# Pacing of the sync queue's start-up loads and band moves by completion counts

A Trainium2 kernel in raw Bass, reviewed for correctness before it was run.

## The reference

~~~python
import numpy as np
import jax
import jax.numpy as jnp
def _softmax(x, axis=-1):
    return jax.nn.softmax(x, axis=axis)
def _gelu(x):
    return jax.nn.gelu(x, approximate=True)
def _silu(x):
    return jax.nn.silu(x)
def _sigmoid(x):
    return jax.nn.sigmoid(x)
def _layernorm(x, axis=-1, eps=1e-05):
    m = jnp.mean(x, axis=axis, keepdims=True)
    v = jnp.var(x, axis=axis, keepdims=True)
    return (x - m) / jnp.sqrt(v + eps)
def _scatter_add(tgt, idx, src, axis=0):
    return tgt.at[idx].add(src)
def _segment_sum(src, seg, n):
    return jax.ops.segment_sum(src, seg, n)
kernel_name = 'mk_conv_preact_d2_conv_nchw32_r2_99e93e'
def setup_inputs(seed: int=0):
    np.random.seed(seed)
    _w = jnp.asarray
    def _rec_inputs():
        import jax
        import jax.numpy as jnp
        _gk = jax.random.key(seed)
        x = -0.000125 + 0.9999 * jax.random.normal(jax.random.fold_in(_gk, 1), (16, 32, 128, 128), jnp.float32)
        return x
    x = _rec_inputs()
    def _L0_conv_setup():
        import jax, jax.numpy as jnp
        import numpy as np
        STRIDE = 1
        PADDING = 1
        key = jax.random.key(seed)
        k1, k2 = jax.random.split(key)
        x = jax.random.normal(k1, (16, 32, 128, 128), dtype=jnp.float32)
        weight = jax.random.normal(k2, (32, 32, 3, 3), dtype=jnp.float32) * 0.05
        threshold = jnp.array([0.04], dtype=jnp.float32)
        return {'x': x, 'weight': weight, 'threshold': threshold}
    _L0_conv_all = _L0_conv_setup()
    _L0_conv_in = {k: v for k, v in _L0_conv_all.items() if k in ('weight', 'threshold')}
    del _L0_conv_all
    def _L1_conv_setup():
        import jax, jax.numpy as jnp
        import numpy as np
        BS, CIN, COUT, H, W, K = (16, 32, 32, 112, 112, 5)
        key = jax.random.key(seed)
        k1, k2 = jax.random.split(key)
        img = jax.random.normal(k1, (BS, CIN, H, W), dtype=jnp.float32)
        kernel = jax.random.uniform(k2, (COUT, CIN, K, K), dtype=jnp.float32, minval=-0.1, maxval=0.1)
        bias = jnp.zeros((COUT,), dtype=jnp.float32)
        return {'img': img, 'kernel': kernel, 'bias': bias}
    _L1_conv_all = _L1_conv_setup()
    _L1_conv_in = {k: v for k, v in _L1_conv_all.items() if k in ('kernel', 'bias')}
    del _L1_conv_all
    return {'x': x, 'L0_conv_weight': _L0_conv_in['weight'], 'L0_conv_threshold': _L0_conv_in['threshold'], 'L1_conv_kernel': _L1_conv_in['kernel'], 'L1_conv_bias': _L1_conv_in['bias']}
def reference(x, L0_conv_weight, L0_conv_threshold, L1_conv_kernel, L1_conv_bias):
    import jax
    import jax.numpy as jnp
    def _L0_conv_ref(x, weight, threshold):
        import jax, jax.numpy as jnp
        import numpy as np
        STRIDE = 1
        PADDING = 1
        out_c = weight.shape[0]
        thr = jnp.maximum(threshold, 0.0)
        score = jnp.sum(jnp.abs(weight), axis=0) / float(out_c)
        mask = (score - thr > 0.0).astype(weight.dtype)
        ratio = jnp.sum(mask) / mask.size
        mask0 = (score > 0.0).astype(weight.dtype)
        mask = jnp.where(ratio <= 0.01, mask0, mask)
        w_masked = weight * mask[None, :, :, :]
        out = jax.lax.conv_general_dilated(x, w_masked, window_strides=(STRIDE, STRIDE), padding=((PADDING, PADDING), (PADDING, PADDING)), dimension_numbers=('NCHW', 'OIHW', 'NCHW'))
        return out
    def _L1_conv_ref(img, kernel, bias):
        import jax, jax.numpy as jnp
        import numpy as np
        BS, CIN, COUT, H, W, K = (16, 32, 32, 112, 112, 5)
        out_c, in_c, k, _ = kernel.shape
        bs, _, h, w = img.shape
        new_h, new_w = (h + k - 1, w + k - 1)
        pad = (k - 1) // 2
        pimg = jnp.pad(img, ((0, 0), (0, 0), (pad, pad), (pad, pad)))
        kc = k // 2
        idx = np.arange(k)
        kny = (k - 1 - idx - kc) % new_h
        knx = (k - 1 - idx - kc) % new_w
        pkernel = jnp.zeros((out_c, in_c, new_h, new_w), img.dtype)
        pkernel = pkernel.at[:, :, kny[:, None], knx[None, :]].set(kernel)
        X = jnp.fft.fft2(pimg)
        Kf = jnp.fft.fft2(pkernel)
        Y = jnp.einsum('bihw,oihw->bohw', X, Kf)
        y = jnp.fft.ifft2(Y).real
        return y[:, :, pad:new_h - pad, pad:new_w - pad] + bias[None, :, None, None]
    def _gn(v, G=16, eps=1e-05):
        B_, C_, H_, W_ = v.shape
        g = v.reshape(B_, G, C_ // G, H_, W_)
        m = jnp.mean(g, axis=(2, 3, 4), keepdims=True)
        s = jnp.var(g, axis=(2, 3, 4), keepdims=True)
        return ((g - m) / jnp.sqrt(s + eps)).reshape(v.shape)
    def _ln_c(v, eps=1e-06):
        m = jnp.mean(v, axis=1, keepdims=True)
        s = jnp.var(v, axis=1, keepdims=True)
        return (v - m) / jnp.sqrt(s + eps)
    def _ln_t(v, eps=1e-05):
        m = jnp.mean(v, axis=-1, keepdims=True)
        s = jnp.var(v, axis=-1, keepdims=True)
        return (v - m) / jnp.sqrt(s + eps)
    def _to_tokens(v):
        B_, C_, H_, W_ = v.shape
        return v.reshape(B_, C_, H_ * W_).transpose(0, 2, 1)
    def _from_tokens(t, like):
        B_, C_, H_, W_ = like.shape
        return t.transpose(0, 2, 1).reshape(B_, C_, H_, W_)
    x = x + _L0_conv_ref(_gn(x), L0_conv_weight, L0_conv_threshold)
    x = x + _L1_conv_ref(_gn(x), L1_conv_kernel, L1_conv_bias)
    return x
_drawn_inputs = setup_inputs
def setup_inputs(seed=0):
    import zlib
    import numpy as np
    out = dict(_drawn_inputs(seed))
    spreads = {'L1_conv_bias': (0.0, 0.1)}
    factors = {}
    for name, (base, spread) in spreads.items():
        noise = np.random.default_rng([zlib.crc32(name.encode()), seed]).standard_normal(out[name].shape)
        drawn = base * np.exp(spread * noise) if base else spread * noise
        out[name] = jnp.asarray(drawn.astype(out[name].dtype))
    for name, factor in factors.items():
        out[name] = (out[name] * factor).astype(out[name].dtype)
    return out
~~~

## The kernel before

This version passed the check below.

Parts that the change does not touch are left out, as marked.

~~~python
from contextlib import ExitStack
import concourse.bass as bass
import concourse.mybir as mybir
F32 = mybir.dt.float32
F16 = mybir.dt.float16
U32 = mybir.dt.uint32
ALU = mybir.AluOpType
ACT = mybir.ActivationFunctionType
AX = mybir.AxisListType
C = 32
Q = 4
P = Q * C
K3, K5 = 3, 5
GROUP = 2
EPS = 1e-5
BANKS = 4
LAG = 3
ALONE = 8
MEMBERS = Q * GROUP
T3, T5 = K3 * K3, K5 * K5
X3_BANK, X5_BANK = 0, 4
X_SLOTS, MID_SLOTS = 2, 5
XB_SLOTS, MB_SLOTS = 6, 3
SPARE = 4
PIECES = 2
PIX = 2.0 ** 7
WTOP = 2.0 ** 14
def two_blocks(nc, x, w3_dram, thr_dram, w5_dram, bias_dram, mix_dram, out):
    N, _, H, W = x.shape
    HALVES = 2 * N
    STEPS = HALVES + LAG
    PITCH = W + 4
    A = H // (2 * Q * Q)
    R3, R5 = A * Q + K3 - 1, A * Q + K5 - 1
    with ExitStack() as ctx:
        def sbuf(name, shape, dt=F32):
            return ctx.enter_context(nc.sbuf_tensor(name, shape, dt))
        def sem(name):
            return ctx.enter_context(nc.semaphore(name))
        mv_dram = nc.dram_tensor("mv_scratch", (N, P, 2, 2), F32, kind="Internal").ap()
        x_bands = sbuf("x_bands", [P, XB_SLOTS, R3, W])
        mid_bands = sbuf("mid_bands", [P, MB_SLOTS, R5, W])
        x_own = sbuf("x_own", [P, X_SLOTS, BANKS, A * W])
        mid = sbuf("mid", [P, MID_SLOTS, BANKS, A * W])
        conv_out = sbuf("conv_out", [P, BANKS, A * W])
        x3_hi = sbuf("x3_hi", [P, R3, PITCH], F16)
        x3_lo = sbuf("x3_lo", [P, R3, PITCH], F16)
        x5_hi = sbuf("x5_hi", [P, R5, PITCH], F16)
        x5_lo = sbuf("x5_lo", [P, R5, PITCH], F16)
        mix_in = sbuf("mix_in", [P, P + MEMBERS])
        mix, which = mix_in[:, 0:P], mix_in[:, P:P + MEMBERS]
        apart = sbuf("apart", [P, 2, MEMBERS])
        members = sbuf("members", [P, 2, MEMBERS])
        bn_in = sbuf("bn_in", [P, 2, 2, BANKS, 6])
        bn_out = sbuf("bn_out", [P, 2, BANKS, 6])
        mv = sbuf("mv", [P, 2, 2])
        every_mv = sbuf("every_mv", [P, P, 2, 2])
        deviation = sbuf("deviation", [P, P])
        product = sbuf("product", [P, 2, P])
        sums = sbuf("sums", [P, 2, 2])
        gmean = sbuf("gmean", [P, 2])
        gvar = sbuf("gvar", [P, 2])
        root = sbuf("root", [P, 2])
        rinv = sbuf("rinv", [P, 2])
        newton = sbuf("newton", [P, 2])
        gscale = sbuf("gscale", [P, 2])
        nbias = sbuf("nbias", [P, 2])
        zeros = sbuf("zeros", [P, 2 * W])
        w3 = sbuf("w3", [P, T3, C])
        w5 = sbuf("w5", [P, T5, C])
        w3n = sbuf("w3n", [P, T3, C])
        s3_hi = sbuf("s3_hi", [P, T3, C], F16)
        s3_lo = sbuf("s3_lo", [P, T3, C], F16)
        s5_hi = sbuf("s5_hi", [P, T5, C], F16)
        s5_lo = sbuf("s5_lo", [P, T5, C], F16)
        thr = sbuf("thr", [P, 1])
        bias = sbuf("bias", [P, 1])
        ones = sbuf("ones", [P, P])
        across = sbuf("across", [P, 2, C])
        turned = sbuf("turned", [P, 2, C])
        total = sbuf("total", [P, 2])
        warm = sbuf("warm", [P, A * W], F16)
        score = sbuf("score", [P, T3])
        mask = sbuf("mask", [P, T3])
        mask0 = sbuf("mask0", [P, T3])
        small = sbuf("small", [P, 8])
        bound = sbuf("bound", [P, 2])
        power = sbuf("power", [P, 2])
        wfac = sbuf("wfac", [P, 2])
        unscale = sbuf("unscale", [P, 2])
        psum = ctx.enter_context(nc.psum_tensor("psum", [P, 8, A * W], F32))
        w3_loaded = sem("w3_loaded")
        thr_loaded = sem("thr_loaded")
        w_loaded = sem("w_loaded")
        w5_bounded = sem("w5_bounded")
        bias_loaded = sem("bias_loaded")
        w5_scaled = sem("w5_scaled")
        w5_hi_made = sem("w5_hi_made")
        wchain = sem("wchain")
        ones_set = sem("ones_set")
        warm_set = sem("warm_set")
        zeroed = sem("zeroed")
        w5_split = sem("w5_split")
        x_bands_in = [sem(f"x_bands_in{n}") for n in range(XB_SLOTS)]
        mid_bands_in = [sem(f"mid_bands_in{n}") for n in range(MB_SLOTS)]
        x_own_in = [sem(f"x_own_in{n}") for n in range(X_SLOTS)]
        out_stored = [sem(f"out_stored{n}") for n in range(MID_SLOTS)]
        x3_hi_go = sem("x3_hi_go")
        x3_lo_go = sem("x3_lo_go")
        bank3_go = sem("bank3_go")
        x5_hi_go = sem("x5_hi_go")
        x5_lo_go = sem("x5_lo_go")
        w3_go = sem("w3_go")
        apart_go = sem("apart_go")
        c3_whole = sem("c3_whole")
        a5_whole = sem("a5_whole")
        high3_whole = sem("high3_whole")
        b5_whole = sem("b5_whole")
        members_mixed = sem("members_mixed")
        mv_ready = sem("mv_ready")
        mv_out = sem("mv_out")
        mv_in = sem("mv_in")
        mix_loaded = sem("mix_loaded")
        mid1_moved = sem("mid1_moved")
        hi3_done = sem("hi3_done")
        hi5_done = sem("hi5_done")
        act_scaled = sem("act_scaled")
        scale_known = sem("scale_known")
        zeros_set = sem("zeros_set")
        conv5_out = sem("conv5_out")
        root_ready = sem("root_ready")
        norm1 = sem("norm1")
        norm2 = sem("norm2")
        scaled = sem("scaled")
        mid_scaled = sem("mid_scaled")
        first_cleared = sem("first_cleared")
        mid_made = sem("mid_made")
        bn_x = sem("bn_x")
        bn_mid = sem("bn_mid")
        var_ready = sem("var_ready")
        gstep = sem("gstep")
        out_added = sem("out_added")
        late_out = sem("late_out")
        late_added = sem("late_added")
        bias_added = sem("bias_added")
        last_out = sem("last_out")
        def has3(s):
            return 0 <= s < HALVES
        def has5(s):
            return LAG <= s < HALVES + LAG
        def exchanged(s):
            if s == 2:
                return [("x", 2)]
            if not (LAG <= s < HALVES and s % 2):
                return []
            return [("mid", s // 2)] + ([("x", (s + 3) // 2)] if (s + 3) // 2 < N else [])
        EXCHANGES = [s for s in range(HALVES) if exchanged(s)]
        def exchange_number(s):
            return EXCHANGES.index(s) + 1
        LATE = HALVES - LAG - 1
        HALF_BANKS = BANKS // 2
        LAST = HALVES - 1
        LAST_GROUPS = (slice(HALF_BANKS, BANKS), slice(0, HALF_BANKS))
        def added_before(k, b):
            return BANKS * min(k, LATE) + HALF_BANKS * max(k - LATE, 0) + b
        def column(kind):
            return slice(0, 1) if kind == "x" else slice(1, 2)
        ROOTS = [("x", 0), ("x", 1), ("mid", 0)] + [stat for t in range(HALVES) for stat in exchanged(t)]
        MOVES = Q * Q + 2
        ON_SCALAR = range(1, LAG + 1)
        CLEARED = 4 + XB_SLOTS + 2 * MB_SLOTS
        def quad(q):
            return slice(q * C, (q + 1) * C)
        def own_rows(image, r, j):
            return image.rearrange("c (r i m j) w -> r j c (i m) w", r=2, i=BANKS, j=Q)[r, j]
        def as_rows(t, j, slot, banks=slice(0, BANKS)):
            return t[quad(j), slot, banks, :].rearrange("p i (m w) -> p (i m) w", w=W)
        def band(r, i, halo):
            first = A * Q * (BANKS * r + i) - halo
            return max(first, 0), min(first + A * Q + 2 * halo, H), max(-first, 0)
        def pad_rows(r, halo):
            return (0, slice(0, halo)) if r == 0 else (Q - 1, slice(A * Q + halo, A * Q + 2 * halo))
        def piece(h, i, j):
            first = A * i - (1 if j >= 2 and i else 0)
            last = A * (i + 1) + (1 if j < 2 and i + 1 < BANKS else 0)
            top = 2 + j + A * (first - A * i)
            return (mid_bands[quad(i), h % MB_SLOTS, top:top + A * (last - first - 1) + 1:A, :],
                    as_rows(mid, j, h % MID_SLOTS)[:, first:last, :])
        block = ctx.enter_context(nc.Block())
        @block.sync
        def _(sp):
            def load_own(h):
                for j in range(Q):
                    sp.dma_start(as_rows(x_own, j, h % X_SLOTS), own_rows(x[h // 2], h % 2, j),
                                 ).then_inc(x_own_in[h % X_SLOTS], 16)
            def store_out(k, banks, quads=range(Q)):
                for j in quads:
                    sp.dma_start(own_rows(out[k // 2], k % 2, j)[:, A * banks.start:A * banks.stop, :],
                                 as_rows(mid, j, k % MID_SLOTS, banks)).then_inc(out_stored[k % MID_SLOTS], 16)
            def load_bands(h):
                for i in range(Q):
                    y0, y1, at = band(h % 2, i, 1)
                    sp.dma_start(x_bands[quad(i), h % XB_SLOTS, at:at + y1 - y0, :], x[h // 2][:, y0:y1, :],
                                 ).then_inc(x_bands_in[h % XB_SLOTS], 16)
            def move_mid(h):
                sp.wait_ge(mid_made, PIECES * (h + 1))
                for i in range(Q):
                    for j in range(Q):
                        to, rows = piece(h, i, j)
                        sp.dma_start(to, rows).then_inc(mid_bands_in[h % MB_SLOTS], 16)
            def move_edges(n, source, to):
                sp.wait_ge(mid_made, PIECES * (2 * n + source + 1))
                for e in range(2):
                    if source < to:
                        sp.dma_start(mid_bands[quad(0), (2 * n + 1) % MB_SLOTS, e, :],
                                     mid[quad(2 + e), 2 * n % MID_SLOTS, BANKS - 1, (A - 1) * W:A * W],
                                     ).then_inc(mid_bands_in[(2 * n + 1) % MB_SLOTS], 16)
                    else:
                        sp.dma_start(mid_bands[quad(Q - 1), 2 * n % MB_SLOTS, 2 + A * Q + e, :],
                                     mid[quad(e), (2 * n + 1) % MID_SLOTS, 0, 0:W],
                                     ).then_inc(mid_bands_in[2 * n % MB_SLOTS], 16)
            for q in range(Q // 2):
                sp.dma_start(w3[quad(q), :, :], w3_dram.rearrange("i a b o -> i (a b) o")).then_inc(w3_loaded, 16)
            load_bands(0)
            load_bands(1)
            for q in range(Q):
                sp.dma_start(w5[quad(q), :, :], w5_dram.rearrange("i a b o -> i (a b) o")).then_inc(w_loaded, 16)
            load_bands(2)
            load_bands(3)
            load_own(0)
            load_own(1)
            sp.wait_ge(mid_made, PIECES)
            load_own(2)
            move_mid(0)
            move_edges(0, 1, 0)
            load_bands(4)
            load_own(3)
            move_edges(0, 0, 1)
            load_bands(5)
            move_mid(2)
            load_bands(6)
            load_bands(7)
            sp.wait_ge(a5_whole, 1)
            load_own(LAG + 1)
            move_edges(1, 1, 0)
            move_edges(1, 0, 1)
            move_mid(LAG)
            load_own(LAG + 2)
            load_bands(8)
            for s in range(LAG + 1, STEPS + 1):
                if has5(s - 1):
                    k = s - 1 - LAG
                    if k < LATE:
                        sp.wait_ge(out_added, BANKS * (k + 1))
                        store_out(k, slice(0, BANKS))
                    elif k == LAST:
                        for g, banks in enumerate(LAST_GROUPS):
                            sp.wait_ge(last_out, g + 1)
                            store_out(k, banks, range(Q // 2))
                    else:
                        sp.wait_ge(late_added, k - LATE + 1)
                        store_out(k, slice(HALF_BANKS, BANKS))
                        sp.wait_ge(out_added, added_before(k, HALF_BANKS))
                        store_out(k, slice(0, HALF_BANKS))
                if has3(s + XB_SLOTS - 1):
                    sp.wait_ge(norm1, s + 1)
                    load_bands(s + XB_SLOTS - 1)
                if has3(s):
                    if s % 2:
                        move_edges(s // 2, 1, 0)
                        move_edges(s // 2, 0, 1)
                    move_mid(s)
                    if has3(s + X_SLOTS):
                        load_own(s + X_SLOTS)
            for n in range(MID_SLOTS):
                sp.wait_ge(out_stored[n], 16 * Q * sum(1 if k < LATE else 2 for k in range(n, HALVES, MID_SLOTS)))
        @block.gpsimd
        def _(pool):
            for t in (x3_hi, x3_lo, x5_hi, x5_lo):
                nc.gpsimd.memset(t[:, :, 0:2], 0.0)
                nc.gpsimd.memset(t[:, :, PITCH - 2:PITCH], 0.0).then_inc(zeroed, 1)
            cleared = 4
            for n in range(XB_SLOTS):
                pool.wait_ge(zeroed, cleared)
                q, at = pad_rows(n % 2, 1)
                nc.gpsimd.memset(x_bands[quad(q), n, at, :], 0.0).then_inc(zeroed, 1)
                cleared += 1
            for n in range(MB_SLOTS):
                for r in range(2):
                    pool.wait_ge(zeroed, cleared)
                    q, at = pad_rows(r, 2)
                    nc.gpsimd.memset(mid_bands[quad(q), n, at, :], 0.0).then_inc(zeroed, 1)
                    cleared += 1
            pool.wait_ge(zeroed, CLEARED)
            pool.wait_ge(w5_bounded, 1)
            nc.gpsimd.tensor_scalar(w5[:, :, :], w5[:, :, :], wfac[:, 1:2], None, ALU.mult).then_inc(w5_scaled, 1)
            pool.wait_ge(w5_hi_made, 1)
            nc.gpsimd.tensor_tensor(s5_lo[:, :, :], w5[:, :, :], s5_hi[:, :, :], ALU.subtract).then_inc(w5_split, 1)
            pool.wait_ge(mid_made, PIECES * 2)
            for i in range(Q):
                for j in range(Q):
                    to, rows = piece(1, i, j)
                    pool.dma_start(to, rows).then_inc(mid1_moved, 16)
            def add_out(k, b):
                pool.wait_ge(conv5_out, added_before(k, b + 1))
                m = mid[:, k % MID_SLOTS, b, :]
                nc.gpsimd.tensor_tensor(m, m, conv_out[:, b, :], ALU.add).then_inc(out_added, 1)
            for k in range(LAST):
                for b in range(BANKS if k < LATE else HALF_BANKS):
                    add_out(k, b)
                if k == LATE + 1:
                    pool.wait_ge(bias_loaded, 16 * Q)
                    pool.wait_ge(norm2, HALVES)
                    m = mid[:, LAST % MID_SLOTS, :, :]
                    nc.gpsimd.tensor_scalar(m, m, bias[:, 0:1], None, ALU.add).then_inc(bias_added, 1)
        @block.scalar
        def _(act):
            def take_root(stat):
                act.wait_ge(var_ready, ROOTS.index(stat) + 1)
                at = column(stat[0])
                nc.scalar.activation(root[:, at], gvar[:, at], ACT.Sqrt).then_inc(root_ready, 1)
            def high3(h):
                act.wait_ge(norm1, h + 1)
                if h:
                    act.wait_ge(high3_whole, h)
                nc.scalar.activation(x3_hi[:, :, 2:2 + W], x_bands[:, h % XB_SLOTS, :, :], ACT.Copy).then_inc(hi3_done, 1)
                act.drain().then_inc(x3_hi_go, 1)
            def high3_first():
                act.wait_ge(scale_known, 1)
                act.wait_ge(zeroed, CLEARED)
                nc.scalar.activation(x3_hi[:, :, 2:2 + W], x_bands[:, 0, :, :], ACT.Identity,
                                     bias=nbias[:, 0:1], scale=gscale[:, 0:1]).then_inc(act_scaled, 1)
                act.wait_ge(act_scaled, 1)
                q, at = pad_rows(0, 1)
                nc.scalar.activation(x3_hi[quad(q), at, 2:2 + W], zeros[quad(q), 0:W].rearrange("p (a w) -> p a w", w=W),
                                     ACT.Copy).then_inc(hi3_done, 1)
                act.drain().then_inc(x3_hi_go, 1)
            def high5_first():
                nonlocal by_scalar
                by_scalar += 1
                act.wait_ge(scale_known, 3)
                act.wait_ge(mid_bands_in[0], 16 * MOVES)
                nc.scalar.activation(x5_hi[:, :, 2:2 + W], mid_bands[:, 0, :, :], ACT.Identity,
                                     bias=nbias[:, 1:2], scale=gscale[:, 1:2]).then_inc(act_scaled, 1)
                act.wait_ge(act_scaled, by_scalar)
                q, at = pad_rows(0, 2)
                nc.scalar.activation(x5_hi[quad(q), at, 2:2 + W], zeros[quad(q), :].rearrange("p (a w) -> p a w", w=W),
                                     ACT.Copy).then_inc(hi5_done, 1)
            def high_w5():
                act.wait_ge(w5_scaled, 1)
                nc.scalar.activation(s5_hi[:, :, :], w5[:, :, :], ACT.Copy).then_inc(w5_hi_made, 1)
            def high5(k):
                act.wait_ge(norm2, k + 1)
                if k:
                    act.wait_ge(a5_whole, k)
                nc.scalar.activation(x5_hi[:, :, 2:2 + W], mid_bands[:, k % MB_SLOTS, :, :], ACT.Copy).then_inc(hi5_done, 1)
            def scale_by(which, v):
                nonlocal by_scalar
                by_scalar += 1
                at = slice(which, which + 1)
                nc.scalar.activation(v, v, ACT.Identity, bias=nbias[:, at], scale=gscale[:, at]).then_inc(act_scaled, 1)
                act.wait_ge(act_scaled, by_scalar)
            def normalize3(h):
                act.wait_ge(scale_known, 1 if h < 2 else 2)
                act.wait_ge(x_bands_in[h % XB_SLOTS], 16 * Q * (h // XB_SLOTS + 1))
                act.wait_ge(bn_x, BANKS * (h + 1))
                scale_by(0, x_bands[:, h % XB_SLOTS, :, :])
                q, at = pad_rows(h % 2, 1)
                nc.scalar.activation(x_bands[quad(q), h % XB_SLOTS, at, :],
                                     zeros[quad(q), 0:W].rearrange("p (a w) -> p a w", w=W), ACT.Copy).then_inc(norm1, 1)
            def normalize5(k):
                n = k % MB_SLOTS
                act.wait_ge(scale_known, 3 + k // 2)
                act.wait_ge(mid_bands_in[n], 16 * (MOVES * (k // MB_SLOTS + 1) - (Q * Q if n == 1 else 0)))
                if k == 1:
                    act.wait_ge(mid1_moved, 16 * Q * Q)
                scale_by(1, mid_bands[:, n, :, :])
                q, at = pad_rows(k % 2, 2)
                nc.scalar.activation(mid_bands[quad(q), n, at, :],
                                     zeros[quad(q), :].rearrange("p (a w) -> p a w", w=W), ACT.Copy).then_inc(norm2, 1)
            def take_conv5(k, b):
                if k == 0 and b == 0:
                    act.wait_ge(bias_loaded, 16 * Q)
                act.wait_ge(b5_whole, k + 1)
                if k:
                    act.wait_ge(out_added, added_before(k - 1, b + 1))
                nc.scalar.activation(conv_out[:, b, :], psum[:, X5_BANK + b, :], ACT.Identity,
                                     bias=bias[:, 0:1], scale=unscale[:, 1:2]).then_inc(conv5_out, 1)
            def spread_stats(s):
                e = exchange_number(s)
                act.wait_ge(mv_ready, e)
                act.dma_start(mv_dram[e - 1], mv[:, :, :]).then_inc(mv_out, 16)
            def gather_stats(s):
                e = exchange_number(s)
                act.wait_ge(mv_out, 16 * e)
                act.dma_start(every_mv[:, :, :, :].rearrange("p q k v -> p (q k v)"),
                              mv_dram[e - 1:e].rearrange("a q k v -> a (q k v)").to_broadcast([P, 4 * P]),
# ... lines 398 to 410 left out
            for s in range(STEPS + 1):
                gathered = exchanged(s - 1)
                if has5(s - 1) and s <= LAST + LAG:
                    k = s - 1 - LAG
                    for b in range(BANKS if k < LATE else HALF_BANKS):
                        take_conv5(k, b)
                if LATE + LAG < s <= LAST + LAG:
# ... lines 418 to 436 left out
                elif s == 2:
                    high3(3)
                    take_root(("mid", 0))
                    high5_first()
                else:
                    if has5(s + 1):
                        normalize5(s + 1 - LAG)
                    if has3(s + 1):
                        high3(s + 1)
                    if has5(s + 1):
                        high5(s + 1 - LAG)
                if exchanged(s) and s >= LAG:
                    spread_stats(s)
            for g, banks in enumerate(LAST_GROUPS):
# ... lines 451 to 455 left out
        def _(dve):
# ... lines 457 to 476 left out
            def largest(w, n):
                own_step(nc.vector.tensor_reduce(bound[:, n:n + 1], w[:, :, :].rearrange("p t o -> p (t o)"), AX.X,
                                                 ALU.max, apply_absolute_value=True))
            def power_of_two(n):
                at = slice(n, n + 1)
                own_step(nc.vector.tensor_scalar(power[:, at], total[:, at], 2.0 ** -100, None, ALU.max))
                own_step(nc.vector.tensor_scalar(power[:, at].bitcast(U32), power[:, at].bitcast(U32), 0x7F800000, None,
                                                 ALU.bitwise_and))
                own_step(nc.vector.reciprocal(wfac[:, at], power[:, at]))
                own_step(nc.vector.tensor_scalar(wfac[:, at], wfac[:, at], WTOP, None, ALU.mult))
            def undo_power(n):
                at = slice(n, n + 1)
                nc.vector.tensor_scalar(unscale[:, at], power[:, at], 1.0 / (WTOP * PIX), None, ALU.mult)
            def split_w3():
                own_step(nc.vector.tensor_scalar(w3n[:, :, :], w3n[:, :, :], wfac[:, 0:1], None, ALU.mult))
                own_step(nc.vector.tensor_copy(s3_hi[:, :, :], w3n[:, :, :]))
                nc.vector.tensor_tensor(s3_lo[:, :, :], w3n[:, :, :], s3_hi[:, :, :], ALU.subtract).then_inc(w3_go, 1)
            def setup3():
                dve.wait_ge(w3_loaded, 16 * Q)
                own_step(nc.vector.tensor_reduce(score[:, :], w3[:, :, :], AX.X, ALU.add,
                                                 apply_absolute_value=True))
                largest(w3, 0)
                dve.wait_ge(thr_loaded, 16)
                own_step(nc.vector.tensor_scalar(small[:, 0:1], thr[:, :], 0.0, None, ALU.max))
                own_step(nc.vector.tensor_scalar(mask[:, :], score[:, :], 1.0 / C, small[:, 0:1], ALU.mult, ALU.is_gt))
                own_step(nc.vector.tensor_scalar(mask0[:, :], score[:, :], 1.0 / C, 0.0, ALU.mult, ALU.is_gt))
# ... lines 503 to 512 left out
            def stats_in(h, banks):
                dve.wait_ge(x_bands_in[h % XB_SLOTS], 16 * Q * (h // XB_SLOTS + 1))
                for b in banks:
                    rows = x_bands[:, h % XB_SLOTS, 1 + A * b:1 + A * (b + 1), :]
                    nc.vector.bn_stats(bn_in[:, h // 2 % 2, h % 2, b, :], rows.rearrange("p a w -> p (a w)")).then_inc(bn_x, 1)
            def aggregate(kind, n, told=None):
                if kind == "x":
                    dve.wait_ge(bn_x, BANKS * 2 * (n + 1))
                    src = bn_in[:, n % 2, :, :, :]
                else:
                    dve.wait_ge(bn_mid, BANKS * 2 * (n + 1))
                    src = bn_out[:, :, :, :]
                ins = nc.vector.bn_aggr(mv[:, 0 if kind == "x" else 1, :], src.rearrange("p r b k -> p (r b k)"))
                if told is not None:
                    ins.then_inc(told, 1)
            def set_apart(kind, n):
                at = 0 if kind == "x" else 1
                dve.wait_ge(bn_x if kind == "x" else bn_mid, BANKS * 2 * (n + 1))
                src = bn_in[:, n % 2, :, :, :] if kind == "x" else bn_out[:, :, :, :]
                stat_step(nc.vector.bn_aggr(mv[:, at, :], src.rearrange("p r b k -> p (r b k)")))
                dve.wait_ge(mix_loaded, 16)
                for v in range(2):
                    nc.vector.tensor_scalar(apart[:, v, :], which, mv[:, at, v:v + 1], None, ALU.mult).then_inc(apart_go, 1)
            def combine(stat):
                at = column(stat[0])
# ... lines 538 to 575 left out
            def normalize3(h):
                dve.wait_ge(x_bands_in[h % XB_SLOTS], 16 * Q * (h // XB_SLOTS + 1))
                v = x_bands[:, h % XB_SLOTS if h else SPARE, :, :]
                nc.vector.tensor_scalar(v, x_bands[:, h % XB_SLOTS, :, :], gmean[:, 0:1], gscale[:, 0:1], ALU.subtract, ALU.mult).then_inc(scaled, 1)
                dve.wait_ge(scaled, h + 1 - (len(ON_SCALAR) if h else 0))
                q, at = pad_rows(h % 2, 1)
                pad = x_bands[quad(q), h % XB_SLOTS if h else SPARE, at, :]
                if h:
                    nc.vector.memset(pad, 0.0).then_inc(norm1, 1)
                else:
                    nc.vector.memset(pad, 0.0).then_inc(first_cleared, 1)
                    dve.wait_ge(first_cleared, 1)
                    nc.vector.drain().then_inc(norm1, 1)
            def normalize5_first():
                dve.wait_ge(mid_bands_in[0], 16 * MOVES)
                dve.wait_ge(hi5_done, 1)
                v = mid_bands[:, 0, :, :]
# ... lines 593 to 598 left out
            def low3(h):
                dve.wait_ge(hi3_done, h + 1)
                if h:
                    dve.wait_ge(c3_whole, h)
                nc.vector.tensor_tensor(x3_lo[:, :, 2:2 + W], x_bands[:, h % XB_SLOTS if h else SPARE, :, :], x3_hi[:, :, 2:2 + W],
                                        ALU.subtract).then_inc(x3_lo_go, 1)
            def low5(k):
                dve.wait_ge(hi5_done, k + 1)
                if k:
                    dve.wait_ge(b5_whole, k)
                nc.vector.tensor_tensor(x5_lo[:, :, 2:2 + W], mid_bands[:, k % MB_SLOTS, :, :], x5_hi[:, :, 2:2 + W],
                                        ALU.subtract).then_inc(x5_lo_go, 1)
            def take_conv3(h):
                if h >= MID_SLOTS:
                    dve.wait_ge(out_stored[h % MID_SLOTS], 16 * Q * (h // MID_SLOTS))
                dve.wait_ge(x_own_in[h % X_SLOTS], 16 * Q * (h // X_SLOTS + 1))
                dve.wait_ge(c3_whole, h + 1)
                each = BANKS // PIECES
                for p in range(PIECES):
                    at = slice(each * p, each * (p + 1))
                    nc.vector.scalar_tensor_tensor(mid[:, h % MID_SLOTS, at, :],
                                                   psum[:, X3_BANK + at.start:X3_BANK + at.stop, :], unscale[:, 0:1],
                                                   x_own[:, h % X_SLOTS, at, :], ALU.mult, ALU.add).then_inc(mid_made, 1)
                dve.drain().then_inc(bank3_go, 1)
            def stats_out(h):
# ... lines 624 to 626 left out
            def take_late(k):
                dve.wait_ge(b5_whole, k + 1)
                if k == LATE:
                    dve.wait_ge(bias_loaded, 16 * Q)
                    dve.wait_ge(out_added, BANKS * LATE)
                else:
                    dve.wait_ge(late_added, k - LATE)
                at = slice(HALF_BANKS, BANKS)
# ... lines 635 to 643 left out
            set_apart("x", 0)
            dve.wait_ge(w_loaded, 16 * Q)
            largest(w5, 1)
            dve.drain().then_inc(bank3_go, 1)
# ... lines 648 to 689 left out
            for s in range(LAG + 1, STEPS):
# ... lines 691 to 711 left out
                if exchanged(s):
                    aggregate("mid", s // 2, None if len(exchanged(s)) > 1 else mv_ready)
                    if len(exchanged(s)) > 1:
                        aggregate("x", (s + 3) // 2, mv_ready)
# ... lines 716 to 724 left out
        def _(pe):
            def columns(k):
                for dx in sorted(range(k), key=lambda d: abs(d - k // 2)):
                    x0 = 2 - k // 2 + dx
                    yield dx, x0, max(0, 2 - x0), min(W, W + 2 - x0)
            def pairs(w, src, k, bank, start=False, every=None):
                for dx, x0, c0, c1 in columns(k):
                    for dy in range(1, k):
                        at = dx * k + k - 1 - dy
                        for i in range(Q):
                            for J in range(2):
                                top = 2 * J + dy
                                ins = nc.tensor.matmul(
                                    psum[2 * C * J:2 * C * (J + 1), bank + i, :].rearrange("p (a w) -> p a w", a=A)[:, :, c0:c1],
                                    w[quad(i), at:at + 2, :].rearrange("p t o -> p (t o)"),
                                    src[quad(i), top:top + A * (A - 1) + 1:A, x0 + c0:x0 + c1],
                                    start=start and dx == k // 2 and dy == 1, stop=True, skip_group_check=True,
                                    tile_position=(i * C, 2 * C * J))
                    if dx == 1 and every is not None:
                        pe.nop().then_inc(every, -1)
                return ins
            def singles(w, src, k, bank):
                for dx, x0, c0, c1 in columns(k):
                    for i in range(Q):
                        for j in range(Q):
                            dy = 0 if j % 2 == 0 else k - 1
                            at = dx * k + k - 1 - dy
                            ins = nc.tensor.matmul(
                                psum[quad(j), bank + i, :].rearrange("p (a w) -> p a w", a=A)[:, :, c0:c1], w[quad(i), at, :],
                                src[quad(i), j + dy:j + dy + A * (A - 1) + 1:A, x0 + c0:x0 + c1],
                                start=False, stop=True, skip_group_check=True, tile_position=(i * C, j * C))
                return ins
            def pairs3_high():
                pe.wait_ge(bank3_go, 1)
                pe.wait_ge(x3_hi_go, 1)
                pairs(s3_hi, x3_hi, K3, X3_BANK, start=True, every=x3_hi_go)
                pairs(s3_lo, x3_hi, K3, X3_BANK, every=bank3_go)
            def pairs3_low():
# ... lines 763 to 768 left out
            def pairs5_high():
                pe.wait_ge(x5_hi_go, 1)
                pairs(s5_hi, x5_hi, K5, X5_BANK, start=True, every=x5_hi_go)
                pairs(s5_lo, x5_hi, K5, X5_BANK)
            def singles5():
# ... lines 774 to 779 left out
            def mix_members(stat):
                pe.wait_ge(apart_go, 2 * (ROOTS.index(stat) + 1))
                nc.tensor.matmul(psum[:, X5_BANK, 0:2 * MEMBERS], mix, apart[:, :, :].rearrange("p v r -> p (v r)"),
                                 start=True, stop=True).then_inc(members_mixed, 1)
            def keep_warm(n):
                for _ in range(n):
                    nc.tensor.matmul(psum[:, X5_BANK + 3, :], warm[:, 0:P], warm[:, :], start=True, stop=True)
            only = [pe.engine]
            step = pe.alloc_register("step")
# ... lines 789 to 836 left out
_INS = ["x", "L0_conv_weight", "L0_conv_threshold", "L1_conv_kernel", "L1_conv_bias"]
def kernel(**inputs):
    import numpy as np
    import concourse.bacc as bacc
    from concourse.bass_utils import run_bass_kernel_spmd as run
    nc = bacc.Bacc("TRN2", target_bir_lowering=False, num_devices=1)
    arrays, args = {}, []
    for name in _INS:
        a = np.ascontiguousarray(inputs[name])
        if a.ndim == 4 and a.shape[2] in (K3, K5):
            a = np.ascontiguousarray(a.transpose(1, 3, 2, 0)[:, :, ::-1, :])
        arrays[name + "_dram"] = a
        args.append(nc.dram_tensor(name + "_dram", a.shape, mybir.dt.from_np(a.dtype), kind="ExternalInput").ap())
    group = (np.arange(P) % C) // GROUP
    mix = (group[:, None] == group[None, :]).astype(np.float32) / (Q * GROUP)
    member = np.arange(P) // C * GROUP + np.arange(P) % GROUP
    which = (member[:, None] == np.arange(MEMBERS)[None, :]).astype(np.float32)
    mix = np.ascontiguousarray(np.concatenate([mix, which], axis=1))
    arrays["mix_dram"] = mix
    args.append(nc.dram_tensor("mix_dram", mix.shape, F32, kind="ExternalInput").ap())
    shape = arrays["x_dram"].shape
    args.append(nc.dram_tensor("out_dram", shape, F32, kind="ExternalOutput").ap())
# ... lines 859 to 861 left out
~~~

## The change

The sync engine used to issue its start-up DMAs back to back between its waits on other engines, filling the shared DMA engines, so urgent small transfers such as the statistics exchange had to wait behind bulk loads. The change bounds how much the sync queue keeps outstanding. A new helper, `landed`, holds each transfer of a group of four until at most about three earlier ones remain, counting completions first on the previous group's semaphore and then on the group's own. `move_mid` gets a `paced` option that holds its third and fourth batches of four pieces in the same way. Consumers keep their full-count waits and the steady-state loop is unchanged.

~~~diff
--- before.py
+++ after.py
@@ -22,8 +22,9 @@
 X_SLOTS, MID_SLOTS = 2, 5
 XB_SLOTS, MB_SLOTS = 6, 3
 SPARE = 4
 PIECES = 2
+IN_FLIGHT = 3
 PIX = 2.0 ** 7
 WTOP = 2.0 ** 14
 def two_blocks(nc, x, w3_dram, thr_dram, w5_dram, bias_dram, mix_dram, out):
     N, _, H, W = x.shape
@@ -188,24 +189,35 @@
                     as_rows(mid, j, h % MID_SLOTS)[:, first:last, :])
         block = ctx.enter_context(nc.Block())
         @block.sync
         def _(sp):
-            def load_own(h):
+            def landed(i, before, before_base, own, own_base):
+                if i < IN_FLIGHT:
+                    sp.wait_ge(before, 16 * (before_base + Q - IN_FLIGHT + i + 1))
+                else:
+                    sp.wait_ge(own, 16 * (own_base + i + 1 - IN_FLIGHT))
+            def load_own(h, behind=None):
                 for j in range(Q):
+                    if behind is not None:
+                        landed(j, *behind, x_own_in[h % X_SLOTS], Q * (h // X_SLOTS))
                     sp.dma_start(as_rows(x_own, j, h % X_SLOTS), own_rows(x[h // 2], h % 2, j),
                                  ).then_inc(x_own_in[h % X_SLOTS], 16)
             def store_out(k, banks, quads=range(Q)):
                 for j in quads:
                     sp.dma_start(own_rows(out[k // 2], k % 2, j)[:, A * banks.start:A * banks.stop, :],
                                  as_rows(mid, j, k % MID_SLOTS, banks)).then_inc(out_stored[k % MID_SLOTS], 16)
-            def load_bands(h):
+            def load_bands(h, behind=None):
                 for i in range(Q):
+                    if behind is not None:
+                        landed(i, *behind, x_bands_in[h % XB_SLOTS], Q * (h // XB_SLOTS))
                     y0, y1, at = band(h % 2, i, 1)
                     sp.dma_start(x_bands[quad(i), h % XB_SLOTS, at:at + y1 - y0, :], x[h // 2][:, y0:y1, :],
                                  ).then_inc(x_bands_in[h % XB_SLOTS], 16)
-            def move_mid(h):
+            def move_mid(h, paced=False):
                 sp.wait_ge(mid_made, PIECES * (h + 1))
                 for i in range(Q):
+                    if paced and i > 1:
+                        sp.wait_ge(mid_bands_in[h % MB_SLOTS], 16 * Q * (i - 1))
                     for j in range(Q):
                         to, rows = piece(h, i, j)
                         sp.dma_start(to, rows).then_inc(mid_bands_in[h % MB_SLOTS], 16)
             def move_edges(n, source, to):
@@ -223,24 +235,25 @@
                 sp.dma_start(w3[quad(q), :, :], w3_dram.rearrange("i a b o -> i (a b) o")).then_inc(w3_loaded, 16)
             load_bands(0)
             load_bands(1)
             for q in range(Q):
+                landed(q, x_bands_in[1], 0, w_loaded, 0)
                 sp.dma_start(w5[quad(q), :, :], w5_dram.rearrange("i a b o -> i (a b) o")).then_inc(w_loaded, 16)
-            load_bands(2)
-            load_bands(3)
-            load_own(0)
-            load_own(1)
+            load_bands(2, (w_loaded, 0))
+            load_bands(3, (x_bands_in[2], 0))
+            load_own(0, (x_bands_in[3], 0))
+            load_own(1, (x_own_in[0], 0))
             sp.wait_ge(mid_made, PIECES)
-            load_own(2)
-            move_mid(0)
+            load_own(2, (x_own_in[1], 0))
+            move_mid(0, paced=True)
             move_edges(0, 1, 0)
-            load_bands(4)
-            load_own(3)
+            load_bands(4, (mid_bands_in[0], MOVES - Q))
+            load_own(3, (x_bands_in[4], 0))
             move_edges(0, 0, 1)
-            load_bands(5)
-            move_mid(2)
-            load_bands(6)
-            load_bands(7)
+            load_bands(5, (x_own_in[1], Q))
+            move_mid(2, paced=True)
+            load_bands(6, (mid_bands_in[2], Q * Q - Q))
+            load_bands(7, (x_bands_in[0], Q))
             sp.wait_ge(a5_whole, 1)
             load_own(LAG + 1)
             move_edges(1, 1, 0)
             move_edges(1, 0, 1)
~~~

## The check

The check is the build for the chip, then a run in the instruction-level simulator with its race detector on. The run must end, and the outputs must be finite and agree with the reference within bounds. The ways it can end:

A. it passes
B. a data race: two accesses to the same memory (SBUF, PSUM or DRAM) that nothing orders, a PSUM bank conflict among them
C. a semaphore race: a wait that different increments can meet, or an increment or clear that is not ordered with a wait and can change what the wait sees
D. deadlock or hang: instructions wait on each other for ever, whether the build finds the cycle, the simulator stops, or the run times out
E. NaN or inf turns up in an output or on the way
F. wrong values: finite, but they differ from the reference by more than the check allows
G. a read of memory that was never written or still holds another tile's data, or an access out of bounds
H. the build refuses the kernel: no space, an operand or instruction that the hardware rules do not allow, or a check of the builder such as low-precision accumulation
I. the chip stops the program with an error

## The review, before the run

Only the sync engine's program changes. No tile, address, shape or arithmetic is touched, so the questions are whether the new waits can be met and whether each has a definite meaning.

**Counts, with Q = 4, IN_FLIGHT = 3, MOVES = 18.**
- `w5`: `x_bands_in[1]` at 32, 48, 64 (total 64), then `w_loaded` at 16 with three issued. Reachable.
- `load_bands(2)`, `load_bands(3)`, `load_own(0)`, `load_own(1)`: 32, 48, 64 on the previous group, then 16 on their own. Reachable.
- `load_own(2)`: `x_own_in[1]` to 64, then `x_own_in[0]` at 16·(4+1) = 80. The first load gave 64 and three more are issued. Reachable.
- `move_mid(0, paced=True)`: 64 with 8 pieces issued, 128 with 12 issued. Reachable.
- `load_bands(4, (mid_bands_in[0], MOVES - Q))`: 256, 272, 288. Sixteen pieces and two edges give 288. Reachable.
- `load_own(3)`: `x_bands_in[4]` to 64, then `x_own_in[1]` at 80. `load_bands(5)`: 96, 112, 128 on `x_own_in[1]`. Reachable.
- `move_mid(2)`: 64 and 128 on `mid_bands_in[2]`. `load_bands(6)`: 224, 240, 256 of 256, then `x_bands_in[0]` at 80. `load_bands(7)`: 96, 112, 128, then `x_bands_in[1]` at 80. Reachable.

Every new wait is on transfers the sync engine has already issued, so no new cycle with another engine appears.

**Memory order.** Slot reuse still rests on the old waits, such as `sp.wait_ge(mid_made, PIECES)` before `load_own(2)`. Program order is kept and waits are only added. Readers still wait for whole groups: `16 * Q * (h // XB_SLOTS + 1)` for bands, `16 * MOVES` for the first mid half, `16 * Q` for `w_loaded`. No new data race or uninitialised read is visible. Numerics and PSUM are unchanged.

**What the intermediate counts mean.** This deserves the least trust. At `landed(q, x_bands_in[1], 0, w_loaded, 0)` with q = 0, the wait is for 32. All four transfers of `load_bands(1)` have been issued, each adds 16 to `x_bands_in[1]`, and nothing orders their completions. Any two can supply the 32, as can partial increments from all four. The Trainium skill, in "DMA: Bandwidth & Descriptors", says completion is not FIFO per issuing engine, and that a count shared by transfers in flight does not tell which has landed.

The same holds for the wait for 48, for `w_loaded` at 16 with three loads outstanding, and for `16 * Q * (i - 1)` in `move_mid`, where 64 is asked of eight outstanding pieces. Only the waits equal to a full issued total, such as 64 on `x_bands_in[1]`, have one possible set of increments.

In the code shown, the old program never waits on such a count. Each slot has its own semaphore (`x_bands_in`, `mid_bands_in`, `x_own_in`, `out_stored`), and each DMA wait equals everything issued on that semaphore so far. Waits on partial counts of `out_added` are fed by one engine in program order, so their increments are ordered.

No datum depends on the intermediate waits, so values would come out right if they were tolerated. A race detector that checks semaphores need not know that the wait is only for pacing. It sees a threshold that different unordered increments can meet, and the first such place is the wait for 32 before the first `w5` load. The version passes only if the detector treats one queue's DMA completions as ordered.

Chances: A 0.28, B 0.03, C 0.62, D 0.03, E 0.005, F 0.01, G 0.005, H 0.015, I 0.005.

Forecast: C.

## The result

The version failed with a semaphore race.

~~~text
SemaphoreRace: SP (I-63) waits for semaphore $113 x_bands_in1 >= 32, which can be met by SP (I-58) (incremented it to 16), SP (I-59) (incremented it to 32) and also by SP (I-60) (incremented it to 48), SP (I-61) (incremented it to 64): on hardware the wait may pass after either.
~~~

## The repair

A later version passed the same check. Against the failing version:

~~~diff
--- before.py
+++ after.py
@@ -17,19 +17,18 @@
 LAG = 3
 ALONE = 8
 MEMBERS = Q * GROUP
 T3, T5 = K3 * K3, K5 * K5
 X3_BANK, X5_BANK = 0, 4
 X_SLOTS, MID_SLOTS = 2, 5
 XB_SLOTS, MB_SLOTS = 6, 3
 SPARE = 4
 PIECES = 2
-IN_FLIGHT = 3
 PIX = 2.0 ** 7
 WTOP = 2.0 ** 14
 def two_blocks(nc, x, w3_dram, thr_dram, w5_dram, bias_dram, mix_dram, out):
     N, _, H, W = x.shape
     HALVES = 2 * N
     STEPS = HALVES + LAG
     PITCH = W + 4
     A = H // (2 * Q * Q)
     R3, R5 = A * Q + K3 - 1, A * Q + K5 - 1
@@ -184,45 +183,38 @@
         def piece(h, i, j):
             first = A * i - (1 if j >= 2 and i else 0)
             last = A * (i + 1) + (1 if j < 2 and i + 1 < BANKS else 0)
             top = 2 + j + A * (first - A * i)
             return (mid_bands[quad(i), h % MB_SLOTS, top:top + A * (last - first - 1) + 1:A, :],
                     as_rows(mid, j, h % MID_SLOTS)[:, first:last, :])
         block = ctx.enter_context(nc.Block())
         @block.sync
         def _(sp):
-            def landed(i, before, before_base, own, own_base):
-                if i < IN_FLIGHT:
-                    sp.wait_ge(before, 16 * (before_base + Q - IN_FLIGHT + i + 1))
-                else:
-                    sp.wait_ge(own, 16 * (own_base + i + 1 - IN_FLIGHT))
-            def load_own(h, behind=None):
+            def load_own(h, behind=None, count=0):
                 for j in range(Q):
-                    if behind is not None:
-                        landed(j, *behind, x_own_in[h % X_SLOTS], Q * (h // X_SLOTS))
+                    if behind is not None and j == 1:
+                        sp.wait_ge(behind, 16 * count)
                     sp.dma_start(as_rows(x_own, j, h % X_SLOTS), own_rows(x[h // 2], h % 2, j),
                                  ).then_inc(x_own_in[h % X_SLOTS], 16)
             def store_out(k, banks, quads=range(Q)):
                 for j in quads:
                     sp.dma_start(own_rows(out[k // 2], k % 2, j)[:, A * banks.start:A * banks.stop, :],
                                  as_rows(mid, j, k % MID_SLOTS, banks)).then_inc(out_stored[k % MID_SLOTS], 16)
-            def load_bands(h, behind=None):
+            def load_bands(h, behind=None, count=0):
                 for i in range(Q):
-                    if behind is not None:
-                        landed(i, *behind, x_bands_in[h % XB_SLOTS], Q * (h // XB_SLOTS))
+                    if behind is not None and i == 1:
+                        sp.wait_ge(behind, 16 * count)
                     y0, y1, at = band(h % 2, i, 1)
                     sp.dma_start(x_bands[quad(i), h % XB_SLOTS, at:at + y1 - y0, :], x[h // 2][:, y0:y1, :],
                                  ).then_inc(x_bands_in[h % XB_SLOTS], 16)
-            def move_mid(h, paced=False):
+            def move_mid(h):
                 sp.wait_ge(mid_made, PIECES * (h + 1))
                 for i in range(Q):
-                    if paced and i > 1:
-                        sp.wait_ge(mid_bands_in[h % MB_SLOTS], 16 * Q * (i - 1))
                     for j in range(Q):
                         to, rows = piece(h, i, j)
                         sp.dma_start(to, rows).then_inc(mid_bands_in[h % MB_SLOTS], 16)
             def move_edges(n, source, to):
                 sp.wait_ge(mid_made, PIECES * (2 * n + source + 1))
                 for e in range(2):
                     if source < to:
                         sp.dma_start(mid_bands[quad(0), (2 * n + 1) % MB_SLOTS, e, :],
                                      mid[quad(2 + e), 2 * n % MID_SLOTS, BANKS - 1, (A - 1) * W:A * W],
@@ -230,35 +222,34 @@
                     else:
                         sp.dma_start(mid_bands[quad(Q - 1), 2 * n % MB_SLOTS, 2 + A * Q + e, :],
                                      mid[quad(e), (2 * n + 1) % MID_SLOTS, 0, 0:W],
                                      ).then_inc(mid_bands_in[2 * n % MB_SLOTS], 16)
             for q in range(Q // 2):
                 sp.dma_start(w3[quad(q), :, :], w3_dram.rearrange("i a b o -> i (a b) o")).then_inc(w3_loaded, 16)
             load_bands(0)
             load_bands(1)
             for q in range(Q):
-                landed(q, x_bands_in[1], 0, w_loaded, 0)
                 sp.dma_start(w5[quad(q), :, :], w5_dram.rearrange("i a b o -> i (a b) o")).then_inc(w_loaded, 16)
-            load_bands(2, (w_loaded, 0))
-            load_bands(3, (x_bands_in[2], 0))
-            load_own(0, (x_bands_in[3], 0))
-            load_own(1, (x_own_in[0], 0))
+            load_bands(2, x_bands_in[1], Q)
+            load_bands(3, x_bands_in[2], Q)
+            load_own(0, x_bands_in[3], Q)
+            load_own(1, x_own_in[0], Q)
             sp.wait_ge(mid_made, PIECES)
-            load_own(2, (x_own_in[1], 0))
-            move_mid(0, paced=True)
+            load_own(2, x_own_in[1], Q)
+            move_mid(0)
             move_edges(0, 1, 0)
-            load_bands(4, (mid_bands_in[0], MOVES - Q))
-            load_own(3, (x_bands_in[4], 0))
+            load_bands(4, mid_bands_in[0], MOVES)
+            load_own(3, x_bands_in[4], Q)
             move_edges(0, 0, 1)
-            load_bands(5, (x_own_in[1], Q))
-            move_mid(2, paced=True)
-            load_bands(6, (mid_bands_in[2], Q * Q - Q))
-            load_bands(7, (x_bands_in[0], Q))
+            load_bands(5, x_own_in[1], 2 * Q)
+            move_mid(2)
+            load_bands(6, mid_bands_in[2], Q * Q)
+            load_bands(7, x_bands_in[0], 2 * Q)
             sp.wait_ge(a5_whole, 1)
             load_own(LAG + 1)
             move_edges(1, 1, 0)
             move_edges(1, 0, 1)
             move_mid(LAG)
             load_own(LAG + 2)
             load_bands(8)
             for s in range(LAG + 1, STEPS + 1):
                 if has5(s - 1):
~~~

## Which parts matter

Each of these was run through the same check:

- the repair without its part at lines 26 to 26 (from `IN_FLIGHT = 3`) of the failing version: passed the check
- the repair without its part at lines 215 to 219 (from `def move_mid(h, paced=False):`) of the failing version: passed the check

## Why

**The fault.** The change makes the sync engine wait on part of a group of transfers that share one semaphore. The lines are in `landed`:

`sp.wait_ge(before, 16 * (before_base + Q - IN_FLIGHT + i + 1))`
`sp.wait_ge(own, 16 * (own_base + i + 1 - IN_FLIGHT))`

The first call is `landed(q, x_bands_in[1], 0, w_loaded, 0)` before the `w5` loads. With q = 0, Q = 4 and IN_FLIGHT = 3 the threshold is 16 · (0 + 4 − 3 + 0 + 1) = 32. This is the only sync-engine wait for 32 on that semaphore: the others there ask for 48 and 64 (the next two calls) and for 80 (in `load_bands(7)`). It is therefore the wait in the message.

By then `load_bands(1)` has issued four DMAs, each with `.then_inc(x_bands_in[h % XB_SLOTS], 16)`. These are the four incrementers in the message, I-58 to I-61. In the simulated order I-58 brought the semaphore to 16 and I-59 to 32. Nothing orders the four completions, so I-60 and I-61 could have met the 32 instead. The threshold reads as "the first two have landed" but means only that 32 counts arrived.

The next call, q = 1, asks for 48 and has the same defect. At q = 2 the threshold is 64, everything issued on that semaphore, so only one set of increments can meet it. At q = 3 the wait is for 16 on `w_loaded` with three loads issued, which is ambiguous again. The later groups repeat this pattern, and the paced `move_mid` asks for 64 with eight pieces issued. The tool printed only the first case.

**The repair.** It removes the calls to `landed` and the paced waits, and holds each group that is given `behind` once, before its second transfer, with `sp.wait_ge(behind, 16 * count)`. Every count passed is the whole total issued so far on that semaphore:

- `x_bands_in[1]` to `x_bands_in[4]`, and `x_own_in[0]` and `x_own_in[1]` on first use: `Q`, 64.
- `mid_bands_in[0]`: `MOVES`, 288, from sixteen pieces and two edges.
- `x_own_in[1]` on second use: `2 * Q`, 128, from `load_own(1)` and `load_own(3)`.
- `mid_bands_in[2]`: `Q * Q`, 256.
- `x_bands_in[0]`: `2 * Q`, 128, from `load_bands(0)` and `load_bands(6)`.

Each wait now needs every increment issued, whatever the order of arrival. That cures the ambiguity rather than hiding it, since the wait now says which transfers have landed. The pacing is coarser, and the `w5` loads are no longer held at all.

**What does not matter.** Deleting `IN_FLIGHT = 3` has no effect; the repair passed with the constant left in. The repair also passed with the `paced` body of `move_mid` left in. That run does not clear the paced waits, because the repaired calls are `move_mid(0)` and `move_mid(2)`, so `paced` stays False and the waits are never emitted.

**Not settled.** Whether the paced waits, the 48, or the `w_loaded` wait would each be reported alone was not run. Nothing shown measures whether either form of pacing saves time.

## On a chip

No harm to the data is visible: the version before the change passed without these waits, and the readers shown still wait for whole groups, so a wait met early would only loosen the pacing. The ambiguity itself is real on the chip, because the Trainium skill's page "DMA: Bandwidth & Descriptors" says transfers of one issuing engine need not complete in order and that a count shared by transfers in flight can be filled by the later ones. No chip run is shown.

## The review in hindsight

The review forecast C and named the reported wait: the 32 on `x_bands_in[1]` before the first `w5` load. The deciding step was to stop at "reachable" for only one pass, and then ask of each threshold which increments could supply it. Four transfers of 16 were already issued, so any two could make 32.

It also separated these from waits equal to a full issued total, "such as 64 on `x_bands_in[1]`". That is the line along which the repair was made. It noted too that no datum depends on the partial waits, and did not take this as a reason to forecast a pass. Its remaining doubt, whether completions of one queue count as ordered, was settled by the tool message: they do not.

## What to carry to other kernels

When several DMAs increment one semaphore, compare each wait with the total that can have been issued on it by the time the wait passes, by whichever engine. A smaller threshold can be met by different transfers where nothing orders their completions, and here the detector rejected such a wait even though it was only there for pacing and guarded no data. Pace on the whole total issued so far on the semaphore, as the repair does; issuing the DMAs from one engine does not order their completions.
